# A change to a kernel

A Trainium2 kernel in raw Bass. Each change is traced through the code before it is run; then its result is given, and at the end why.

## The inputs

From the reference program:

~~~python
kernel_name = 'mk_xattn_seq_d1_seqx_r2_da25b8'
~~~

The reference program's inputs, by name, type and shape:

~~~text
x: float32 [4, 2048, 512]
ctx_1024: float32 [4, 77, 512]
mask_BxSxS2_bk1: bool [4, 2048, 77]
L0_xattn_wq: float32 [512, 512]
L0_xattn_wk: float32 [512, 512]
L0_xattn_wv: float32 [512, 512]
L0_xattn_wo: float32 [512, 512]
L0_xattn_gamma: float32 [512]
L0_xattn_beta: float32 [512]
~~~

## The kernel

This version passes the check below.

~~~python
import numpy as np
import concourse.bass as bass
from concourse import mybir
from contextlib import ExitStack
P = 128
NB, LQ, D, H, HD, LK = 4, 2048, 512, 16, 32, 77
KT = D // P
T = NB * LQ // P
NBLK = T // 4
TB = LQ // P
GW = 4 * LK
NG = 4
HH = H // 2
KM = 64
KR = 16
SCALE = float(np.float32(1.0) / np.sqrt(np.float32(HD)))
EPS = 1e-5
MASKED = -3.0e38
XR = 2
NX = 3
YS = 2
STEPS = [(t, 4, half) for t in range(0, T - 4, 4) for half in range(2)]
STEPS += [(t, 2, half) for t in (T - 4, T - 2) for half in range(2)]
STEP_OF = {(t + r, half): e for e, (t, n, half) in enumerate(STEPS) for r in range(n)}
E = len(STEPS)
FIRST = {t: STEP_OF[t - 4, 0] for t in range(4, T - 4, 4)}
SECOND = {t: STEP_OF[t - 5, 1] for t in range(5, T - 4, 4)}
LAG = 5
LAST = T - 8
VFIN = T - 6
def slot(o):
    return o % 2 if o < LAST else 2 + o - LAST
def consts(o):
    return 3 * o if o < VFIN else 3 * VFIN + 2 * (o - VFIN)
def cross_attention_layernorm(nc, x, xT, ctxT, mask, wq, wk, wv, wo, gamma, beta, out):
    f32, f32r, u8 = mybir.dt.float32, mybir.dt.float32r, mybir.dt.uint8
    ALU = mybir.AluOpType
    ACT = mybir.ActivationFunctionType
    AX = mybir.AxisListType
    x_v = x.rearrange("(t p) d -> t p d", p=P)
    out_v = out.rearrange("(t p) d -> t p d", p=P)
    def w_v(w):
        return w.rearrange("(k p) n -> p k n", p=P)
    ctx = ExitStack()
    with ctx:
        def sb(name, shape, dt=f32):
            return ctx.enter_context(nc.sbuf_tensor(name, shape, dt))
        def sem(name):
            return ctx.enter_context(nc.semaphore(name))
        wqh = sb("wqh", [P, KT, D], f32r)
        wql = sb("wql", [P, KT, D], f32r)
        woh = sb("woh", [P, KT, D], f32r)
        wol = sb("wol", [P, KT, D], f32r)
        kh = sb("kh", [P, NG, NB, GW], f32r)
        kl = sb("kl", [P, NG, NB, GW], f32r)
        vm = sb("vm", [P, NB, 2, 4, HD])
        vr = sb("vr", [P, NB, 2, 4, HD])
        msk = sb("msk", [P, 2, TB, LK], u8)
        poison = sb("poison", [P, T])
        pf = sb("pf", [P, 2, TB])
        gam = sb("gam", [P, D])
        bet = sb("bet", [P, D])
        ident = sb("ident", [P, P])
        mhalf = sb("mhalf", [P, 1])
        xraw = sb("xraw", [P, NX, D])
        xh = sb("xh", [P, 2, KT, D], f32r)
        xl = sb("xl", [P, 2, KT, D], f32r)
        pr = sb("pr", [P, H, LK])
        pn = sb("pn", [P, 2, 5, P])
        nm = sb("nm", [P, 2, H])
        sm = sb("sm", [P, 2, H])
        rec = sb("rec", [P, 2, H])
        ptr = sb("ptr", [P, 2, 5, D])
        xres = sb("xres", [P, XR, D])
        st = sb("st", [P, 2 + T - LAST, 6])
        mv = sb("mv", [P, 2 + T - LAST, 2])
        rs = sb("rs", [P, 2 + T - LAST, 3])
        ql0 = sb("ql0", [P, NG, D], f32r)
        ql1 = sb("ql1", [P, NG, D], f32r)
        wv_sb = sb("wv_sb", [P, KT, D])
        with ExitStack() as start:
            def early(name, shape):
                return start.enter_context(nc.sbuf_tensor(name, shape, f32))
            wk_sb = early("wk_sb", [P, KT, D])
            wq_raw = early("wq_raw", [P, KT, D])
            wo_raw = early("wo_raw", [P, KT, D])
            ctx_sb = early("ctx_sb", [P, KT, NB * LK])
            vs = early("vs", [P, NB, 2, 4, 2, HD])
        qh0 = sb("qh0", [P, NG, D], f32r)
        qh1 = sb("qh1", [P, NG, D], f32r)
        z = sb("z", [P, 2, D])
        y = sb("y", [P, YS, D])
        ah = sb("ah", [P, NG, D], f32r)
        al = sb("al", [P, NG, D], f32r)
        qh, ql = (qh0, qh1), (ql0, ql1)
        def z_of(o):
            return z[:, o % 2] if o < VFIN else wv_sb[:, o - VFIN] if o < VFIN + KT else xraw[:, o - VFIN - KT]
        def y_of(o):
            return y[:, o % YS] if o < LAST else z_of(o)
        bank = [ctx.enter_context(nc.psum_tensor(f"bank{i}", [P, 512], f32)) for i in range(8)]
        SB, PTB, AVB, MB = bank[0:2], bank[2:4], bank[4:6], bank[6:8]
        d_k = [sem(f"d_k{k}") for k in range(KT)]
        d_wq = [sem(f"d_wq{k}") for k in range(KT)]
        d_wv, d_wo = (sem(n) for n in ("d_wv", "d_wo"))
        d_vm = [sem(f"d_vm{i}") for i in range(2)]
        d_msk, d_gb = [sem(f"d_msk{i}") for i in range(2)], sem("d_gb")
        d_xt = [sem(f"d_xt{i}") for i in range(NX)]
        d_xr = [sem(f"d_xr{i}") for i in range(XR)]
        d_y = [sem(f"d_y{i}") for i in range(YS)]
        d_end = sem("d_end")
        p_k, p_v, p_q, p_s, p_tp, p_pv, p_o = (
            sem(n) for n in ("p_k", "p_v", "p_q", "p_s", "p_tp", "p_pv", "p_o"))
        a_w, a_k, a_v, a_xh, a_qh, a_pt, a_exp, a_ah, a_ap = (
            sem(n) for n in ("a_w", "a_k", "a_v", "a_xh", "a_qh", "a_pt", "a_exp", "a_ah", "a_ap"))
        v_z, v_w, v_k, v_pf, v_ps, v_ql, v_st, v_max, v_sum, v_rec, v_al, v_res, v_bs, v_bn, v_y = (
            sem(n) for n in ("v_z", "v_w", "v_k", "v_pf", "v_ps", "v_ql", "v_st", "v_max", "v_sum", "v_rec",
                             "v_al", "v_res", "v_bs", "v_bn", "v_y"))
        g_z, g_vz, g_id, g_xl, g_norm, g_c, g_ap, g_y = (
            sem(n) for n in ("g_z", "g_vz", "g_id", "g_xl", "g_norm", "g_c", "g_ap", "g_y"))
        misc = [("q", i) for i in range(4)]
        for t in range(T):
            o = [("o", t - LAG)] if t >= LAG else []
            q = [("q", t + 4)] if t + 4 < T else []
            misc += q + o if t in SECOND else o + q
        misc += [("o", o) for o in range(T - LAG, T)]
        place = {use: n for n, use in enumerate(misc)}
        def misc_bank(use):
            return MB[place[use] % 2]
        def misc_free(pe, use):
            n = place[use] - 2
            if n < 0:
                return
            kind, i = misc[n]
            reader = {"q": v_ql, "o": v_res}[kind]
            pe.wait_ge(reader, i + 1)
        def av_bank(e, gi):
            return (SB if e == E - 1 else AVB)[gi]
        def columns(e):
            t, n, _ = STEPS[e]
            return slice((t % 4) * P, (t % 4 + n) * P)
        block = ctx.enter_context(nc.Block())
        @block.sync
        def _(sp):
            for k in range(KT):
                sp.dma_start(ctx_sb[:, k, :], ctxT[:, k, :]).then_inc(d_k[k], 16)
                sp.dma_start(wk_sb[:, k, :], w_v(wk)[:, k, :]).then_inc(d_k[k], 16)
            def load_slice(n):
                if n >= NX:
                    sp.wait_ge(g_xl, n - NX + 1)
                sp.dma_start(xraw[:, n % NX, :], xT[n // KT, :, n % KT, :]).then_inc(d_xt[n % NX], 16)
            def load_res(t):
                if t >= XR:
                    sp.wait_ge(v_res, t - XR + 1)
                sp.dma_start(xres[:, t % XR], x_v[t]).then_inc(d_xr[t % XR], 16)
            def load_mask(b):
                if b >= 2:
                    sp.wait_ge(v_st, NG * TB * (b - 1))
                    sp.wait_ge(v_ps, b - 1)
                sp.dma_start(msk[:, b % 2].rearrange("p t k -> p (t k)"),
                             mask[:, b * TB * LK:(b + 1) * TB * LK]).then_inc(d_msk[b % 2], 16)
            def place_v(b0, b1, done):
                bs = slice(b0, b1)
                for e in range(2):
                    sp.dma_start(vm[KM * e:KM * e + KM, bs].rearrange("p b h s d -> p (b h s) d"),
                                 vs[0:KM, bs, :, :, e, :].rearrange("p b h s d -> p (b h s) d")).then_inc(done, 16)
                    for s in range(4):
                        row = KM * e + KR * s
                        sp.dma_start(vr[row + KM + KR - LK:row + KR, bs, :, s, :].rearrange("p b h d -> p (b h) d"),
                                     vs[KM:LK, bs, :, s, e, :].rearrange("p b h d -> p (b h) d")).then_inc(done, 16)
            for k in range(KT):
                sp.dma_start(wq_raw[:, k, :], w_v(wq)[:, k, :]).then_inc(d_wq[k], 16)
                load_slice(k)
            sp.dma_start(wv_sb[:], w_v(wv)).then_inc(d_wv, 16)
            load_mask(0)
            for n in range(4, 8):
                load_slice(n)
            sp.dma_start(wo_raw[:], w_v(wo)).then_inc(d_wo, 16)
            for t in range(XR):
                load_res(t)
            sp.dma_start(gam[:], gamma.partition_broadcast(P)).then_inc(d_gb, 16)
            sp.dma_start(bet[:], beta.partition_broadcast(P)).then_inc(d_gb, 16)
            load_mask(1)
            for n in range(8, 10):
                load_slice(n)
            for t in range(T + 3):
                if t + 10 < 4 * NBLK:
                    load_slice(t + 10)
                if t == 1:
                    sp.wait_ge(g_vz, 1)
                    sp.wait_ge(a_v, 1)
                    place_v(0, 1, d_vm[0])
                if t == 3:
                    sp.wait_ge(a_v, NB)
                    place_v(1, NB, d_vm[1])
                if t in (TB + 1, 2 * TB + 1):
                    load_mask(t // TB + 1)
                o = t - LAG - 2
                if 0 <= o < LAST:
                    sp.wait_ge(g_y, o + 1)
                    sp.dma_start(out_v[o], y_of(o)).then_inc(d_y[o % YS], 16)
                if 0 <= t - LAG < T - XR:
                    load_res(t - LAG + XR)
            for o in range(LAST, T):
                if o < VFIN:
                    sp.wait_ge(g_y, o + 1)
                else:
                    sp.wait_ge(v_y, 2 * (o - VFIN + 1))
                sp.dma_start(out_v[o], y_of(o)).then_inc(d_end, 16)
            for i in range(YS):
                sp.wait_ge(d_y[i], 16 * len(range(i, LAST, YS)))
            sp.wait_ge(d_end, 16 * (T - LAST))
        @block.tensor
        def _(pe):
            for k in range(KT):
                pe.wait_ge(d_k[k], 32)
                for g in range(NG):
                    mm = nc.tensor.matmul(bank[g][:, 0:NB * LK], wk_sb[:, k, g * P:(g + 1) * P], ctx_sb[:, k, :],
                                          start=(k == 0), stop=(k == KT - 1))
                    if k == KT - 1:
                        mm.then_inc(p_k, 1)
            def project_v(b):
                if b == 0:
                    pe.wait_ge(d_wv, 16)
                if b >= 2:
                    pe.wait_ge(a_v, b - 1)
                for k in range(KT):
                    last = nc.tensor.matmul(AVB[b % 2][0:LK, :], ctx_sb[:, k, b * LK:(b + 1) * LK], wv_sb[:, k, :],
                                            start=(k == 0), stop=(k == KT - 1))
                last.then_inc(p_v, 1)
            def project_q(i):
                blk, m = i // 4, i % 4
                misc_free(pe, ("q", i))
                if i >= 4:
                    pe.wait_ge(g_xl, 4 * (blk + 1))
                o = misc_bank(("q", i))
                n = 0
                for k in range(KT):
                    if i == 0:
                        pe.wait_ge(v_w, k + 1)
                        pe.wait_ge(g_xl, k + 1)
                    for w, s in ((wqh, xh), (wqh, xl), (wql, xh)):
                        last = nc.tensor.matmul(o[:], w[:, k, m * P:(m + 1) * P], s[:, blk % 2, k, :],
                                                start=(n == 0), stop=(n == 3 * KT - 1))
                        n += 1
                last.then_inc(p_q, 1)
            def scores(t, groups):
                blk, r = t // 4, t % 4
                for g in groups:
                    i = NG * t + g
                    if t == 0:
                        pe.wait_ge(v_k, 4 * g + 4)
                    pe.wait_ge(v_ql, 4 * blk + g + 1)
                    if i >= 2:
                        pe.wait_ge(v_st, i - 1)
                    o = SB[i % 2][:, 0:GW]
                    for n, (w, s) in enumerate(((qh, kh), (qh, kl), (ql, kh))):
                        last = nc.tensor.matmul(o, w[blk % 2][:, g, r * P:(r + 1) * P], s[:, g, t // TB, :],
                                                start=(n == 0), stop=(n == 2))
                    last.then_inc(p_s, 1)
            def transpose_p(t, half):
                n = 2 * t + half
                pe.wait_ge(g_norm, n + 1)
                if n >= 1:
                    pe.wait_ge(a_pt, n)
                for s in range(4):
                    last = nc.tensor.transpose(PTB[0][:, s * P:(s + 1) * P], pn[:, half, s, :], ident[:])
                last.then_inc(p_tp, 1)
                nc.tensor.transpose(PTB[1][:, 0:P], pn[:, half, 4, :], ident[:]).then_inc(p_tp, 1)
            def weigh_v(e):
                t, n, half = STEPS[e]
                b, cols = t // TB, columns(e)
                if e == 0:
                    pe.wait_ge(d_vm[0], 160)
                    pe.wait_ge(d_vm[1], 160)
                pe.wait_ge(a_pt, 2 * (t + n - 1) + half + 1)
                if e == 0:
                    pe.wait_ge(a_v, NB)
                elif e < E - 1:
                    pe.wait_ge(v_al, 2 * e)
                else:
                    pe.wait_ge(v_st, NG * T)
                for v, first in ((vm, True), (vr, False)):
                    for j in range(4):
                        for gi in range(2):
                            rows = slice(KM * gi, KM * gi + KM)
                            c = j if first else 4
                            mm = nc.tensor.matmul(av_bank(e, gi)[HD * j:HD * (j + 1), 0:n * P], v[rows, b, half, j, :],
                                                  ptr[rows, half, c, cols], start=first, stop=not first)
                            if not first and j == 3:
                                mm.then_inc(p_pv, 1)
            def project_o(t):
                r = t % 4
                misc_free(pe, ("o", t))
                o = misc_bank(("o", t))
                n = 0
                for k in range(KT):
                    pe.wait_ge(v_al, 2 * STEP_OF[t, k // 2] + k % 2 + 1)
                    for w, s in ((ah, woh), (ah, wol), (al, woh)):
                        last = nc.tensor.matmul(o[:], w[:, k, r * P:(r + 1) * P], s[:, k, :],
                                                start=(n == 0), stop=(n == 3 * KT - 1))
                        n += 1
                last.then_inc(p_o, 1)
            for i in range(4):
                project_q(i)
            for t in range(T - 4):
                scores(t, (0, 1))
                if t == 0:
                    project_v(0)
                if t == 1:
                    pe.wait_ge(g_id, 2)
                if t in SECOND:
                    project_q(t + 4)
                    weigh_v(SECOND[t])
                elif t >= LAG:
                    project_o(t - LAG)
                if t >= 1:
                    transpose_p(t - 1, 0)
                scores(t, (2, 3))
                if t < 3:
                    project_v(t + 1)
                if t in SECOND:
                    if t == LAG:
                        pe.wait_ge(a_w, KT + 1)
                        pe.wait_ge(v_w, KT + 1)
                    project_o(t - LAG)
                else:
                    project_q(t + 4)
                if t in FIRST:
                    weigh_v(FIRST[t])
                if t >= 1:
                    transpose_p(t - 1, 1)
            scores(T - 4, (0, 1))
            project_o(T - 9)
            transpose_p(T - 5, 0)
            scores(T - 4, (2, 3))
            weigh_v(E - 6)
            transpose_p(T - 5, 1)
            scores(T - 3, (0, 1))
            transpose_p(T - 4, 0)
            weigh_v(E - 5)
            scores(T - 3, (2, 3))
            transpose_p(T - 4, 1)
            project_o(T - 8)
            project_o(T - 7)
            scores(T - 2, (0, 1))
            transpose_p(T - 3, 0)
            scores(T - 2, (2, 3))
            project_o(T - 6)
            transpose_p(T - 3, 1)
            scores(T - 1, (0, 1))
            weigh_v(E - 4)
            transpose_p(T - 2, 0)
            scores(T - 1, (2, 3))
            project_o(T - 5)
            weigh_v(E - 3)
            transpose_p(T - 2, 1)
            transpose_p(T - 1, 0)
            project_o(T - 4)
            transpose_p(T - 1, 1)
            weigh_v(E - 2)
            project_o(T - 3)
            weigh_v(E - 1)
            project_o(T - 2)
            project_o(T - 1)
        @block.scalar
        def _(act):
            def keep(dst, src):
                return nc.scalar.activation(dst, src, ACT.Copy)
            def keep_x(n):
                act.wait_ge(d_xt[n % NX], 16 * (n // NX + 1))
                if n // KT >= 2:
                    act.wait_ge(p_q, 4 * (n // KT - 1))
                keep(xh[:, n // KT % 2, n % KT, :], xraw[:, n % NX, :]).then_inc(a_xh, 1)
            def keep_q(i):
                blk, m = i // 4, i % 4
                act.wait_ge(p_q, i + 1)
                if i == 4:
                    act.wait_ge(v_w, KT)
                if blk >= 2:
                    act.wait_ge(p_s, 4 * NG * (blk - 1))
                keep(qh[blk % 2][:, m, :], misc_bank(("q", i))[:]).then_inc(a_qh, 1)
            def keep_pt(t, half):
                n = 2 * t + half
                cols = slice((t % 4) * P, (t % 4 + 1) * P)
                act.wait_ge(p_tp, 2 * n + 1)
                if t >= 4:
                    act.wait_ge(p_pv, 2 * STEP_OF[t // 4 * 4 - 4, half] + 2)
                keep(ptr[:, half, 0:4, cols], PTB[0][:].rearrange("p (c q) -> p c q", c=4))
                act.wait_ge(p_tp, 2 * n + 2)
                keep(ptr[:, half, 4, cols], PTB[1][:, 0:P]).then_inc(a_pt, 1)
            def exps(t, half):
                act.wait_ge(v_max, 2 * t + half + 1)
                for h in range(HH * half, HH * half + HH):
                    s = pr[:, h, :]
                    last = nc.scalar.activation(s, s, ACT.Exp, bias=nm[:, t % 2, h:h + 1], scale=1.0)
                last.then_inc(a_exp, 1)
            def keep_a(e):
                t, n, half = STEPS[e]
                for gi in range(2):
                    act.wait_ge(p_pv, 2 * e + gi + 1)
                    if t >= 4:
                        act.wait_ge(p_o, t + n - 4)
                    keep(ah[:, 2 * half + gi, columns(e)], av_bank(e, gi)[:, 0:n * P]).then_inc(a_ah, 1)
            def standardise(o):
                e = slot(o)
                act.wait_ge(g_c, consts(o) + 3)
                if YS <= o < LAST:
                    act.wait_ge(d_y[o % YS], 16 * (o // YS))
                nc.scalar.activation(y_of(o), z_of(o), ACT.Identity, bias=rs[:, e, 2:3],
                                     scale=rs[:, e, 1:2]).then_inc(a_ap, 1)
            def keep_k(g):
                act.wait_ge(p_k, g + 1)
                for j in range(4):
                    rows = slice(32 * j, 32 * j + 32)
                    nc.scalar.activation(kh[rows, g, :, j * LK:(j + 1) * LK],
                                         bank[g][rows, 0:NB * LK].rearrange("p (b k) -> p b k", b=NB), ACT.Copy,
                                         scale=SCALE).then_inc(a_k, 1)
            def keep_v(b):
                act.wait_ge(p_v, b + 1)
                keep(vs[0:LK, b].rearrange("p h s e d -> p (h s e d)"), AVB[b % 2][0:LK, :]).then_inc(a_v, 1)
            for k in range(KT):
                act.wait_ge(d_wq[k], 16)
                keep(wqh[:, k, :], wq_raw[:, k, :]).then_inc(a_w, 1)
                keep_x(k)
            act.wait_ge(v_z, 1)
            keep_k(0)
            keep_k(1)
            keep_q(0)
            keep_k(2)
            keep_q(1)
            keep_k(3)
            keep_x(4)
            keep_q(2)
            for n in range(5, 8):
                keep_x(n)
            keep_q(3)
            act.wait_ge(d_wo, 16)
            keep(woh[:], wo_raw[:]).then_inc(a_w, 1)
            for t in range(T - 4):
                if t >= 1 and t - 1 not in SECOND:
                    keep_q(t + 3)
                if t - 1 in FIRST:
                    keep_a(FIRST[t - 1])
                if t >= 2:
                    keep_pt(t - 2, 1)
                if t + 8 < 4 * NBLK:
                    keep_x(t + 8)
                if t > LAG:
                    standardise(t - LAG - 1)
                exps(t, 0)
                if t < 3:
                    keep_v(t)
                if t in SECOND:
                    keep_q(t + 4)
                    keep_a(SECOND[t])
                if t >= 1:
                    keep_pt(t - 1, 0)
                if t == 2:
                    keep_v(3)
                exps(t, 1)
            keep_q(T - 1)
            keep_pt(T - 6, 1)
            standardise(T - 10)
            exps(T - 4, 0)
            keep_pt(T - 5, 0)
            exps(T - 4, 1)
            keep_a(E - 6)
            keep_pt(T - 5, 1)
            standardise(T - 9)
            exps(T - 3, 0)
            keep_pt(T - 4, 0)
            keep_a(E - 5)
            exps(T - 3, 1)
            keep_pt(T - 4, 1)
            standardise(T - 8)
            exps(T - 2, 0)
            keep_pt(T - 3, 0)
            exps(T - 2, 1)
            standardise(T - 7)
            keep_pt(T - 3, 1)
            exps(T - 1, 0)
            keep_a(E - 4)
            keep_pt(T - 2, 0)
            exps(T - 1, 1)
            keep_a(E - 3)
            keep_pt(T - 2, 1)
            keep_pt(T - 1, 0)
            keep_pt(T - 1, 1)
            keep_a(E - 2)
            keep_a(E - 1)
        @block.vector
        def _(dve):
            nc.vector.memset(kh[:].bitcast(f32), 0.0).then_inc(v_z, 1)
            def low_k(g):
                for j in range(4):
                    rows = slice(32 * j, 32 * j + 32)
                    dve.wait_ge(a_k, 4 * g + j + 1)
                    nc.vector.scalar_tensor_tensor(
                        out=kl[rows, g, :, j * LK:(j + 1) * LK],
                        in0=bank[g][rows, 0:NB * LK].rearrange("p (b k) -> p b k", b=NB), scalar=SCALE,
                        in1=kh[rows, g, :, j * LK:(j + 1) * LK].bitcast(f32), op0=ALU.mult,
                        op1=ALU.subtract).then_inc(v_k, 1)
            def mask_all(b):
                ts = slice(b * TB, (b + 1) * TB)
                nc.vector.tensor_reduce(pf[:, 0], msk[:, b % 2], AX.X, ALU.min).then_inc(v_pf, 1)
                dve.wait_ge(v_pf, 2 * b + 1)
                nc.vector.tensor_scalar(pf[:, 1], pf[:, 0], MASKED, 10.0, ALU.mult, ALU.mult).then_inc(v_pf, 1)
                dve.wait_ge(v_pf, 2 * b + 2)
                nc.vector.tensor_tensor(poison[:, ts], pf[:, 1], pf[:, 1], ALU.subtract).then_inc(v_ps, 1)
            def low_q(i):
                blk, m = i // 4, i % 4
                dve.wait_ge(a_qh, i + 1)
                nc.vector.tensor_tensor(ql[blk % 2][:, m, :], misc_bank(("q", i))[:],
                                        qh[blk % 2][:, m, :].bitcast(f32), ALU.subtract).then_inc(v_ql, 1)
            def mask_max(t, half):
                b = t // TB
                if half == 0:
                    dve.wait_ge(d_msk[b % 2], 16 * (b // 2 + 1))
                if t >= 1:
                    dve.wait_ge(g_norm, 2 * (t - 1) + half + 1)
                for g in (2 * half, 2 * half + 1):
                    i = NG * t + g
                    dve.wait_ge(p_s, i + 1)
                    nc.vector.scalar_tensor_tensor(
                        out=pr[:, 4 * g:4 * g + 4, :],
                        in0=msk[:, b % 2, t % TB, :].unsqueeze(1).broadcast_to([P, 4, LK]), scalar=MASKED,
                        in1=SB[i % 2][:, 0:GW].rearrange("p (h k) -> p h k", h=4),
                        op0=ALU.mult, op1=ALU.add).then_inc(v_st, 1)
                dve.wait_ge(v_st, NG * t + 2 * half + 2)
                nc.vector.tensor_reduce(nm[:, t % 2, HH * half:HH * half + HH], pr[:, HH * half:HH * half + HH, :],
                                        AX.X, ALU.max, negate=True).then_inc(v_max, 1)
            def row_sums(t, half):
                hs = slice(HH * half, HH * half + HH)
                n = 2 * t + half + 1
                dve.wait_ge(a_exp, n)
                nc.vector.tensor_reduce(sm[:, t % 2, hs], pr[:, hs, :], AX.X, ALU.add).then_inc(v_sum, 1)
                dve.wait_ge(v_sum, n)
                nc.vector.reciprocal(rec[:, t % 2, hs], sm[:, t % 2, hs]).then_inc(v_rec, 1)
            def low_a(e):
                t, n, half = STEPS[e]
                for gi in range(2):
                    g, cols = 2 * half + gi, columns(e)
                    dve.wait_ge(a_ah, 2 * e + gi + 1)
                    nc.vector.tensor_tensor(al[:, g, cols], av_bank(e, gi)[:, 0:n * P], ah[:, g, cols].bitcast(f32),
                                            ALU.subtract).then_inc(v_al, 1)
            def residual(o):
                e = slot(o)
                dve.wait_ge(p_o, o + 1)
                dve.wait_ge(d_xr[o % XR], 16 * (o // XR + 1))
                if 2 <= o < VFIN:
                    dve.wait_ge(a_ap, o - 1)
                nc.vector.tensor_tensor(z_of(o), misc_bank(("o", o))[:], xres[:, o % XR, :],
                                        ALU.add).then_inc(v_res, 1)
                dve.wait_ge(v_res, o + 1)
                nc.vector.bn_stats(st[:, e], z_of(o)).then_inc(v_bs, 1)
                dve.wait_ge(v_bs, o + 1)
                nc.vector.bn_aggr(mv[:, e], st[:, e]).then_inc(v_bn, 1)
            def finish_1(o):
                dve.wait_ge(v_bn, o + 1)
                nc.vector.scalar_tensor_tensor(out=y_of(o), in0=z_of(o), scalar=mv[:, slot(o), 0:1], in1=gam[:],
                                               op0=ALU.subtract, op1=ALU.mult).then_inc(v_y, 1)
            def finish_2(o):
                dve.wait_ge(v_y, 2 * (o - VFIN) + 1)
                dve.wait_ge(g_c, consts(o) + 2)
                nc.vector.scalar_tensor_tensor(out=y_of(o), in0=y_of(o), scalar=rs[:, slot(o), 1:2], in1=bet[:],
                                               op0=ALU.mult, op1=ALU.add).then_inc(v_y, 1)
            for k in range(KT):
                dve.wait_ge(a_w, k + 1)
                nc.vector.tensor_tensor(wql[:, k, :], wq_raw[:, k, :], wqh[:, k, :].bitcast(f32),
                                        ALU.subtract).then_inc(v_w, 1)
            dve.wait_ge(g_z, 1)
            low_k(0)
            low_k(1)
            low_q(0)
            low_k(2)
            low_q(1)
            low_k(3)
            low_q(2)
            low_q(3)
            for t in range(T - 4):
                if t >= 1:
                    row_sums(t - 1, 1)
                if t in SECOND:
                    low_a(FIRST[t - 1])
                mask_max(t, 0)
                if t == 0:
                    dve.wait_ge(a_w, KT + 1)
                    nc.vector.tensor_tensor(wol[:], wo_raw[:], woh[:].bitcast(f32), ALU.subtract).then_inc(v_w, 1)
                if t >= 1 and t - 1 not in SECOND:
                    low_q(t + 3)
                if t in SECOND:
                    low_q(t + 4)
                    low_a(SECOND[t])
                mask_max(t, 1)
                row_sums(t, 0)
                if t >= LAG:
                    residual(t - LAG)
                if t % TB == 2:
                    mask_all(t // TB)
            row_sums(T - 5, 1)
            mask_max(T - 4, 0)
            low_q(T - 1)
            mask_max(T - 4, 1)
            row_sums(T - 4, 0)
            residual(T - 9)
            row_sums(T - 4, 1)
            low_a(E - 6)
            mask_max(T - 3, 0)
            low_a(E - 5)
            mask_max(T - 3, 1)
            row_sums(T - 3, 0)
            residual(T - 8)
            row_sums(T - 3, 1)
            mask_max(T - 2, 0)
            residual(T - 7)
            mask_max(T - 2, 1)
            row_sums(T - 2, 0)
            residual(T - 6)
            row_sums(T - 2, 1)
            mask_max(T - 1, 0)
            mask_max(T - 1, 1)
            row_sums(T - 1, 0)
            low_a(E - 4)
            row_sums(T - 1, 1)
            low_a(E - 3)
            finish_1(T - 6)
            finish_2(T - 6)
            residual(T - 5)
            finish_1(T - 5)
            residual(T - 4)
            finish_2(T - 5)
            finish_1(T - 4)
            low_a(E - 2)
            finish_2(T - 4)
            low_a(E - 1)
            residual(T - 3)
            finish_1(T - 3)
            finish_2(T - 3)
            residual(T - 2)
            finish_1(T - 2)
            finish_2(T - 2)
            residual(T - 1)
            finish_1(T - 1)
            finish_2(T - 1)
        @block.gpsimd
        def _(pool):
            nc.gpsimd.memset(kl[:].bitcast(f32), 0.0).then_inc(g_z, 1)
            nc.gpsimd.memset(mhalf[:], -0.5)
            nc.gpsimd.memset(ident[:], 0.0).then_inc(g_id, 1)
            pool.wait_ge(g_id, 1)
            nc.gpsimd.affine_select(out=ident[:], in_=ident[:], compare_op=ALU.not_equal, fill=1.0, base=0,
                                    pattern=[[-1, P]], channel_multiplier=1).then_inc(g_id, 1)
            nc.gpsimd.memset(vr[:], 0.0).then_inc(g_vz, 1)
            def low_x(n):
                pool.wait_ge(a_xh, n + 1)
                if n // KT >= 2:
                    pool.wait_ge(p_q, 4 * (n // KT - 1))
                nc.gpsimd.tensor_tensor(xl[:, n // KT % 2, n % KT, :], xraw[:, n % NX, :],
                                        xh[:, n // KT % 2, n % KT, :].bitcast(f32), ALU.subtract).then_inc(g_xl, 1)
            def normalise(t, half):
                hs = slice(HH * half, HH * half + HH)
                pool.wait_ge(v_rec, 2 * t + half + 1)
                if t >= 1:
                    pool.wait_ge(p_tp, 2 * (2 * (t - 1) + half) + 2)
                nc.gpsimd.tensor_tensor(pn[:, half, 0:4, :].rearrange("p s (e k) -> p (s e) k", e=2), pr[:, hs, 0:KM],
                                        rec[:, t % 2, hs].unsqueeze(2).broadcast_to([P, HH, KM]), ALU.mult)
                nc.gpsimd.tensor_tensor(pn[:, half, 4, :].rearrange("p (e s k) -> p s e k", e=2, s=4),
                                        pr[:, hs, LK - KR:LK].rearrange("p (s e) k -> p s e k", e=2),
                                        rec[:, t % 2, hs].rearrange("p (s e) -> p s e", e=2).unsqueeze(3)
                                        .broadcast_to([P, 4, 2, KR]), ALU.mult).then_inc(g_norm, 1)
            def deviation(o):
                e = slot(o)
                pool.wait_ge(v_ps, o // TB + 1)
                pool.wait_ge(v_bn, o + 1)
                if 2 <= o < LAST:
                    pool.wait_ge(a_ap, o - 1)
                nc.gpsimd.tensor_scalar(rs[:, e, 0:1], mv[:, e, 1:2], EPS, poison[:, o:o + 1], ALU.add,
                                        ALU.add).then_inc(g_c, 1)
                pool.wait_ge(g_c, consts(o) + 1)
                nc.gpsimd.tensor_tensor(rs[:, e, 1:2], rs[:, e, 0:1], mhalf[:], ALU.pow).then_inc(g_c, 1)
                if o < VFIN:
                    pool.wait_ge(g_c, consts(o) + 2)
                    nc.gpsimd.tensor_scalar(rs[:, e, 2:3], mv[:, e, 0:1], -1.0, rs[:, e, 1:2], ALU.mult,
                                            ALU.mult).then_inc(g_c, 1)
            def gain_and_shift(o):
                pool.wait_ge(a_ap, o + 1)
                nc.gpsimd.tensor_tensor(y_of(o), y_of(o), gam[:], ALU.mult).then_inc(g_ap, 1)
                pool.wait_ge(g_ap, o + 1)
                nc.gpsimd.tensor_tensor(y_of(o), y_of(o), bet[:], ALU.add).then_inc(g_y, 1)
            for n in range(8):
                low_x(n)
            for t in range(T - 4):
                if t > LAG:
                    deviation(t - LAG - 1)
                if t >= 1:
                    normalise(t - 1, 1)
                if t == LAG + 2:
                    pool.wait_ge(d_gb, 32)
                if t >= LAG + 2:
                    gain_and_shift(t - LAG - 2)
                if t + 8 < 4 * NBLK:
                    low_x(t + 8)
                normalise(t, 0)
            deviation(T - 10)
            normalise(T - 5, 1)
            gain_and_shift(T - 11)
            normalise(T - 4, 0)
            deviation(T - 9)
            normalise(T - 4, 1)
            gain_and_shift(T - 10)
            normalise(T - 3, 0)
            deviation(T - 8)
            normalise(T - 3, 1)
            gain_and_shift(T - 9)
            deviation(T - 7)
            normalise(T - 2, 0)
            deviation(T - 6)
            normalise(T - 2, 1)
            normalise(T - 1, 0)
            normalise(T - 1, 1)
            gain_and_shift(T - 8)
            deviation(T - 5)
            deviation(T - 4)
            gain_and_shift(T - 7)
            deviation(T - 3)
            deviation(T - 2)
            deviation(T - 1)
def kernel(x, ctx_1024, mask_BxSxS2_bk1, L0_xattn_wq, L0_xattn_wk, L0_xattn_wv, L0_xattn_wo,
           L0_xattn_gamma, L0_xattn_beta):
    import concourse.bacc as bacc
    from concourse.bass_utils import run_bass_kernel_spmd
    nc = bacc.Bacc("TRN2", target_bir_lowering=False, num_devices=1, dynamic_dma_scratch_size=1024)
    c = np.ascontiguousarray
    x2 = np.asarray(x).reshape(NB * LQ, D)
    arrays = {
        "x": c(x2),
        "xT": c(x2.reshape(NBLK, 512, KT, P).transpose(0, 3, 2, 1)),
        "ctxT": c(np.asarray(ctx_1024).reshape(NB * LK, KT, P).transpose(2, 1, 0)),
        "mask": c(np.asarray(mask_BxSxS2_bk1).reshape(T, P, LK).transpose(1, 0, 2).reshape(P, T * LK)),
        "wq": c(L0_xattn_wq), "wk": c(L0_xattn_wk), "wv": c(L0_xattn_wv), "wo": c(np.asarray(L0_xattn_wo).reshape(2, 4, 2, HD, D).transpose(0, 2, 1, 3, 4).reshape(D, D)),
        "gamma": c(L0_xattn_gamma), "beta": c(L0_xattn_beta),
    }
    args = [nc.dram_tensor(n, a.shape, mybir.dt.from_np(a.dtype), kind="ExternalInput").ap() for n, a in arrays.items()]
    out = nc.dram_tensor("out", [NB * LQ, D], mybir.dt.float32, kind="ExternalOutput").ap()
    cross_attention_layernorm(nc, *args, out)
    r = run_bass_kernel_spmd(nc, [arrays], core_ids=[0])
    return r.results[0]["out"].reshape(NB, LQ, D)
~~~

## The check

Each version is built for the chip and then run in the instruction-level simulator with its race detector on. The run must end, and the outputs must be finite and agree with the reference within bounds. A version can fail by a data race, a semaphore race, a deadlock, NaN or inf, wrong values, a read of memory that it has not written, or a refusal by the build. The simulator fills memory that was never written with NaN and refuses most reads of bytes that still belong to an earlier tile. The race detector takes semaphore waits and drains, with what follows from them, as order. Queue order serves between TensorE's matmuls and transposes, except in the row-tile case below; on another engine it does not order a compute instruction's write after an earlier compute instruction's read, whatever the distance. It also counts as data races, when nothing orders them, two engines on one PSUM bank and 32-partition quadrant, reads included; two matmuls from different row tiles of one tiling mode into one bank and quadrant; and two Pool instructions in which different Q7 cores both read or both write the same 16 partitions, the cores being counted from each operand's start partition. A wait on an engine's compute instruction covers its earlier compute instructions. Most reads of SBUF or PSUM bytes last written under another tensor's name are refused, padding included.

## Change 1, to the kernel above

~~~diff
--- before.py
+++ after.py
@@ -9,6 +9,7 @@
 NBLK = T // 4
 TB = LQ // P
 GW = 4 * LK
+PW = 2 * LK
 NG = 4
 HH = H // 2
 KM = 64
@@ -26,6 +27,8 @@
 FIRST = {t: STEP_OF[t - 4, 0] for t in range(4, T - 4, 4)}
 SECOND = {t: STEP_OF[t - 5, 1] for t in range(5, T - 4, 4)}
 LAG = 5
+def q_after(t):
+    return (4,) if t == 0 else (5, 6) if t == 1 else (t + 5,) if t < T - 5 else ()
 LAST = T - 8
 VFIN = T - 6
 def slot(o):
@@ -51,8 +54,8 @@
         wql = sb("wql", [P, KT, D], f32r)
         woh = sb("woh", [P, KT, D], f32r)
         wol = sb("wol", [P, KT, D], f32r)
-        kh = sb("kh", [P, NG, NB, GW], f32r)
-        kl = sb("kl", [P, NG, NB, GW], f32r)
+        kh = sb("kh", [P, NG, 2, NB, PW], f32r)
+        kl = sb("kl", [P, NG, 2, NB, PW], f32r)
         vm = sb("vm", [P, NB, 2, 4, HD])
         vr = sb("vr", [P, NB, 2, 4, HD])
         msk = sb("msk", [P, 2, TB, LK], u8)
@@ -63,38 +66,40 @@
         ident = sb("ident", [P, P])
         mhalf = sb("mhalf", [P, 1])
         xraw = sb("xraw", [P, NX, D])
-        xh = sb("xh", [P, 2, KT, D], f32r)
-        xl = sb("xl", [P, 2, KT, D], f32r)
+        with ExitStack() as split:
+            xh = split.enter_context(nc.sbuf_tensor("xh", [P, 2, KT, D], f32r))
+            xl = split.enter_context(nc.sbuf_tensor("xl", [P, 2, KT, D], f32r))
+        zt = sb("zt", [P, 4 * KT, D])
         pr = sb("pr", [P, H, LK])
         pn = sb("pn", [P, 2, 5, P])
         nm = sb("nm", [P, 2, H])
         sm = sb("sm", [P, 2, H])
         rec = sb("rec", [P, 2, H])
         ptr = sb("ptr", [P, 2, 5, D])
-        xres = sb("xres", [P, XR, D])
         st = sb("st", [P, 2 + T - LAST, 6])
         mv = sb("mv", [P, 2 + T - LAST, 2])
         rs = sb("rs", [P, 2 + T - LAST, 3])
-        ql0 = sb("ql0", [P, NG, D], f32r)
-        ql1 = sb("ql1", [P, NG, D], f32r)
-        wv_sb = sb("wv_sb", [P, KT, D])
+        qth = sb("qth", [P, 2, D], f32r)
+        qtl = sb("qtl", [P, D], f32r)
+        qx0 = sb("qx0", [P, NG, 2, D], f32r)
         with ExitStack() as start:
             def early(name, shape):
                 return start.enter_context(nc.sbuf_tensor(name, shape, f32))
             wk_sb = early("wk_sb", [P, KT, D])
             wq_raw = early("wq_raw", [P, KT, D])
+            wv_sb = early("wv_sb", [P, KT, D])
             wo_raw = early("wo_raw", [P, KT, D])
+            vs = early("vs", [P, NB, 2, 4, 2, HD])
             ctx_sb = early("ctx_sb", [P, KT, NB * LK])
-            vs = early("vs", [P, NB, 2, 4, 2, HD])
-        qh0 = sb("qh0", [P, NG, D], f32r)
-        qh1 = sb("qh1", [P, NG, D], f32r)
+        qx1 = sb("qx1", [P, NG, 2, D], f32r)
+        ah = sb("ah", [P, NG, D], f32r)
+        al = sb("al", [P, NG, D], f32r)
         z = sb("z", [P, 2, D])
         y = sb("y", [P, YS, D])
-        ah = sb("ah", [P, NG, D], f32r)
-        al = sb("al", [P, NG, D], f32r)
-        qh, ql = (qh0, qh1), (ql0, ql1)
+        xres = sb("xres", [P, XR, D])
+        qx = (qx0, qx1)
         def z_of(o):
-            return z[:, o % 2] if o < VFIN else wv_sb[:, o - VFIN] if o < VFIN + KT else xraw[:, o - VFIN - KT]
+            return z[:, o % 2] if o < VFIN else zt[:, o - VFIN]
         def y_of(o):
             return y[:, o % YS] if o < LAST else z_of(o)
         bank = [ctx.enter_context(nc.psum_tensor(f"bank{i}", [P, 512], f32)) for i in range(8)]
@@ -104,6 +109,7 @@
         d_wv, d_wo = (sem(n) for n in ("d_wv", "d_wo"))
         d_vm = [sem(f"d_vm{i}") for i in range(2)]
         d_msk, d_gb = [sem(f"d_msk{i}") for i in range(2)], sem("d_gb")
+        d_kd, d_qx = sem("d_kd"), [sem(f"d_qx{m}") for m in range(NG)]
         d_xt = [sem(f"d_xt{i}") for i in range(NX)]
         d_xr = [sem(f"d_xr{i}") for i in range(XR)]
         d_y = [sem(f"d_y{i}") for i in range(YS)]
@@ -120,7 +126,7 @@
         misc = [("q", i) for i in range(4)]
         for t in range(T):
             o = [("o", t - LAG)] if t >= LAG else []
-            q = [("q", t + 4)] if t + 4 < T else []
+            q = [("q", i) for i in q_after(t)]
             misc += q + o if t in SECOND else o + q
         misc += [("o", o) for o in range(T - LAG, T)]
         place = {use: n for n, use in enumerate(misc)}
@@ -167,22 +173,56 @@
                         row = KM * e + KR * s
                         sp.dma_start(vr[row + KM + KR - LK:row + KR, bs, :, s, :].rearrange("p b h d -> p (b h) d"),
                                      vs[KM:LK, bs, :, s, e, :].rearrange("p b h d -> p (b h) d")).then_inc(done, 16)
+            def pair_k(g):
+                for k, done, n in ((kh, a_k, 4 * g + 4), (kl, v_k, 4 * g + 4)):
+                    sp.wait_ge(done, n)
+                    for u in range(2):
+                        here, there = slice(64 * u, 64 * u + 64), slice(64 - 64 * u, 128 - 64 * u)
+                        sp.dma_start(k[there, g, u].rearrange("p b k -> p (b k)").bitcast(f32),
+                                     k[here, g, u].rearrange("p b k -> p (b k)").bitcast(f32)).then_inc(d_kd, 16)
+            def stack_q(i):
+                blk, m = i // 4, i % 4
+                if blk >= 2:
+                    sp.wait_ge(p_s, 4 * NG * (blk - 1))
+                sp.wait_ge(a_qh, i + 1)
+                for u in range(2):
+                    rows = slice(64 * u, 64 * u + 64)
+                    sp.dma_start(qx[blk % 2][rows, m, u].bitcast(f32), qth[rows, i % 2].bitcast(f32)).then_inc(d_qx[m], 16)
+                sp.wait_ge(v_ql, i + 1)
+                for u in range(2):
+                    here, there = slice(64 * u, 64 * u + 64), slice(64 - 64 * u, 128 - 64 * u)
+                    sp.dma_start(qx[blk % 2][there, m, u].bitcast(f32), qtl[here].bitcast(f32)).then_inc(d_qx[m], 16)
             for k in range(KT):
                 sp.dma_start(wq_raw[:, k, :], w_v(wq)[:, k, :]).then_inc(d_wq[k], 16)
                 load_slice(k)
             sp.dma_start(wv_sb[:], w_v(wv)).then_inc(d_wv, 16)
             load_mask(0)
-            for n in range(4, 8):
-                load_slice(n)
             sp.dma_start(wo_raw[:], w_v(wo)).then_inc(d_wo, 16)
-            for t in range(XR):
-                load_res(t)
             sp.dma_start(gam[:], gamma.partition_broadcast(P)).then_inc(d_gb, 16)
             sp.dma_start(bet[:], beta.partition_broadcast(P)).then_inc(d_gb, 16)
             load_mask(1)
-            for n in range(8, 10):
-                load_slice(n)
+            load_slice(4)
+            pair_k(0)
+            load_slice(5)
+            pair_k(1)
+            stack_q(0)
+            load_slice(6)
+            pair_k(2)
+            stack_q(1)
+            pair_k(3)
+            load_slice(7)
+            stack_q(2)
+            stack_q(3)
+            load_slice(8)
+            load_slice(9)
             for t in range(T + 3):
+                if t == 1:
+                    stack_q(4)
+                if t == 2:
+                    stack_q(5)
+                    stack_q(6)
+                if 3 <= t < T - 4:
+                    stack_q(t + 4)
                 if t + 10 < 4 * NBLK:
                     load_slice(t + 10)
                 if t == 1:
@@ -192,6 +232,8 @@
                 if t == 3:
                     sp.wait_ge(a_v, NB)
                     place_v(1, NB, d_vm[1])
+                    for r in range(XR):
+                        load_res(r)
                 if t in (TB + 1, 2 * TB + 1):
                     load_mask(t // TB + 1)
                 o = t - LAG - 2
@@ -248,14 +290,15 @@
                 for g in groups:
                     i = NG * t + g
                     if t == 0:
-                        pe.wait_ge(v_k, 4 * g + 4)
-                    pe.wait_ge(v_ql, 4 * blk + g + 1)
+                        pe.wait_ge(d_kd, 16 * 4 * NG)
+                    pe.wait_ge(d_qx[g], 64 * (blk + 1))
                     if i >= 2:
                         pe.wait_ge(v_st, i - 1)
-                    o = SB[i % 2][:, 0:GW]
-                    for n, (w, s) in enumerate(((qh, kh), (qh, kl), (ql, kh))):
-                        last = nc.tensor.matmul(o, w[blk % 2][:, g, r * P:(r + 1) * P], s[:, g, t // TB, :],
-                                                start=(n == 0), stop=(n == 2))
+                    for u in range(2):
+                        for k in (kh, kl):
+                            last = nc.tensor.matmul(SB[i % 2][:, u * PW:(u + 1) * PW],
+                                                    qx[blk % 2][:, g, u, r * P:(r + 1) * P], k[:, g, u, t // TB, :],
+                                                    start=(k is kh), stop=(k is kl))
                     last.then_inc(p_s, 1)
             def transpose_p(t, half):
                 n = 2 * t + half
@@ -309,7 +352,7 @@
                 if t == 1:
                     pe.wait_ge(g_id, 2)
                 if t in SECOND:
-                    project_q(t + 4)
+                    project_q(t + 5)
                     weigh_v(SECOND[t])
                 elif t >= LAG:
                     project_o(t - LAG)
@@ -324,7 +367,8 @@
                         pe.wait_ge(v_w, KT + 1)
                     project_o(t - LAG)
                 else:
-                    project_q(t + 4)
+                    for i in q_after(t):
+                        project_q(i)
                 if t in FIRST:
                     weigh_v(FIRST[t])
                 if t >= 1:
@@ -372,13 +416,11 @@
                     act.wait_ge(p_q, 4 * (n // KT - 1))
                 keep(xh[:, n // KT % 2, n % KT, :], xraw[:, n % NX, :]).then_inc(a_xh, 1)
             def keep_q(i):
-                blk, m = i // 4, i % 4
                 act.wait_ge(p_q, i + 1)
-                if i == 4:
-                    act.wait_ge(v_w, KT)
-                if blk >= 2:
-                    act.wait_ge(p_s, 4 * NG * (blk - 1))
-                keep(qh[blk % 2][:, m, :], misc_bank(("q", i))[:]).then_inc(a_qh, 1)
+                if i >= 2:
+                    act.wait_ge(v_ql, i - 1)
+                    act.wait_ge(d_qx[(i - 2) % 4], 64 * ((i - 2) // 4 + 1))
+                keep(qth[:, i % 2, :], misc_bank(("q", i))[:]).then_inc(a_qh, 1)
             def keep_pt(t, half):
                 n = 2 * t + half
                 cols = slice((t % 4) * P, (t % 4 + 1) * P)
@@ -412,7 +454,7 @@
                 act.wait_ge(p_k, g + 1)
                 for j in range(4):
                     rows = slice(32 * j, 32 * j + 32)
-                    nc.scalar.activation(kh[rows, g, :, j * LK:(j + 1) * LK],
+                    nc.scalar.activation(kh[rows, g, j // 2, :, j % 2 * LK:(j % 2 + 1) * LK],
                                          bank[g][rows, 0:NB * LK].rearrange("p (b k) -> p b k", b=NB), ACT.Copy,
                                          scale=SCALE).then_inc(a_k, 1)
             def keep_v(b):
@@ -437,8 +479,9 @@
             act.wait_ge(d_wo, 16)
             keep(woh[:], wo_raw[:]).then_inc(a_w, 1)
             for t in range(T - 4):
-                if t >= 1 and t - 1 not in SECOND:
-                    keep_q(t + 3)
+                if t - 1 not in SECOND:
+                    for i in q_after(t - 1):
+                        keep_q(i)
                 if t - 1 in FIRST:
                     keep_a(FIRST[t - 1])
                 if t >= 2:
@@ -451,14 +494,13 @@
                 if t < 3:
                     keep_v(t)
                 if t in SECOND:
-                    keep_q(t + 4)
+                    keep_q(t + 5)
                     keep_a(SECOND[t])
                 if t >= 1:
                     keep_pt(t - 1, 0)
                 if t == 2:
                     keep_v(3)
                 exps(t, 1)
-            keep_q(T - 1)
             keep_pt(T - 6, 1)
             standardise(T - 10)
             exps(T - 4, 0)
@@ -496,9 +538,9 @@
                     rows = slice(32 * j, 32 * j + 32)
                     dve.wait_ge(a_k, 4 * g + j + 1)
                     nc.vector.scalar_tensor_tensor(
-                        out=kl[rows, g, :, j * LK:(j + 1) * LK],
+                        out=kl[rows, g, j // 2, :, j % 2 * LK:(j % 2 + 1) * LK],
                         in0=bank[g][rows, 0:NB * LK].rearrange("p (b k) -> p b k", b=NB), scalar=SCALE,
-                        in1=kh[rows, g, :, j * LK:(j + 1) * LK].bitcast(f32), op0=ALU.mult,
+                        in1=kh[rows, g, j // 2, :, j % 2 * LK:(j % 2 + 1) * LK].bitcast(f32), op0=ALU.mult,
                         op1=ALU.subtract).then_inc(v_k, 1)
             def mask_all(b):
                 ts = slice(b * TB, (b + 1) * TB)
@@ -508,10 +550,11 @@
                 dve.wait_ge(v_pf, 2 * b + 2)
                 nc.vector.tensor_tensor(poison[:, ts], pf[:, 1], pf[:, 1], ALU.subtract).then_inc(v_ps, 1)
             def low_q(i):
-                blk, m = i // 4, i % 4
                 dve.wait_ge(a_qh, i + 1)
-                nc.vector.tensor_tensor(ql[blk % 2][:, m, :], misc_bank(("q", i))[:],
-                                        qh[blk % 2][:, m, :].bitcast(f32), ALU.subtract).then_inc(v_ql, 1)
+                if i >= 1:
+                    dve.wait_ge(d_qx[(i - 1) % 4], 64 * ((i - 1) // 4 + 1))
+                nc.vector.tensor_tensor(qtl[:], misc_bank(("q", i))[:], qth[:, i % 2, :].bitcast(f32),
+                                        ALU.subtract).then_inc(v_ql, 1)
             def mask_max(t, half):
                 b = t // TB
                 if half == 0:
@@ -586,10 +629,11 @@
                 if t == 0:
                     dve.wait_ge(a_w, KT + 1)
                     nc.vector.tensor_tensor(wol[:], wo_raw[:], woh[:].bitcast(f32), ALU.subtract).then_inc(v_w, 1)
-                if t >= 1 and t - 1 not in SECOND:
-                    low_q(t + 3)
+                if t - 1 not in SECOND:
+                    for i in q_after(t - 1):
+                        low_q(i)
                 if t in SECOND:
-                    low_q(t + 4)
+                    low_q(t + 5)
                     low_a(SECOND[t])
                 mask_max(t, 1)
                 row_sums(t, 0)
@@ -599,7 +643,6 @@
                     mask_all(t // TB)
             row_sums(T - 5, 1)
             mask_max(T - 4, 0)
-            low_q(T - 1)
             mask_max(T - 4, 1)
             row_sums(T - 4, 0)
             residual(T - 9)
~~~

### Trace

1. The diff, in order.
 - Constants: `PW` = 154, and `q_after(t)`, the list of q projections for trip t.
 - `kh`/`kl` reshaped to [P, NG, 2, NB, PW], same bytes.
 - SBUF layout: `zt` over `xh`/`xl`; `qth`, `qtl`, `qx0`, `qx1` replace `qh*`/`ql*`; `wv_sb` becomes early; `xres` moves late; `z_of` uses `zt`.
 - Semaphores `d_kd`, `d_qx[4]`; the `misc` list uses `q_after`.
 - SP: `pair_k`, `stack_q`, reordered loads, `load_res` at t == 3.
 - PE: `scores` waits `d_kd`/`d_qx` and issues four matmuls; q projections run one trip earlier.
 - ACT: `keep_q` writes `qth[:, i % 2]`; its loop guard changes; `keep_k` indices change.
 - DVE: `low_k` indices, `low_q` into `qtl`, loop guard, final `low_q(T - 1)` removed.

2. Space. Permanent bytes up to `mhalf`: 32768 + 39424 + 8192 + 2464 + 256 + 128 + 4096 + 512 + 32 = 87872. With xraw 6144, zt 32768, pr 4928, pn 5120, nm/sm/rec 384, ptr 20480, st/mv/rs about 480, qth/qtl 6144 and qx0 16384, the sum is 180704. The early group is 5 × 8192 + 4928 = 45888; the late group is 45056. The peak is about 226592 of 229376 − 1024 = 228352. By the same count the old peak was about 227808. It fits.

3. Overlays.
 - `qx1` lies on `wk_sb` and `wq_raw`. Its first writer, `stack_q(4)`, waits `a_qh` 5. ACT reached that after `v_ql` 3, and DVE's `wql` reads precede `low_q(2)`; the projections are covered by `p_q`. Closed.
 - `ah` on `wv_sb`: `weigh_v(0)` waits `a_v` NB. Closed.
 - `al` on `wo_raw`: `low_a(0)` follows the chain `v_rec` → `g_norm` → `p_tp` → `a_pt` → `p_pv` → `a_ah`, and `v_rec` covers the earlier `wol` subtraction. Closed.
 - `z`/`y` on `vs`: `residual(0)` needs `p_o`, after PE's `d_vm` waits of 160 each (2 × 5 × 16). Closed.
 - `xres` on `ctx_sb`: loaded after `sp.wait_ge(a_v, NB)`. Closed.
 - `zt` on `xh`: `residual(T-6)` waits `p_o`, after every q projection, and writes each row before reading it. Closed.

4. Scores arithmetic. For u = 0, heads 0 and 1 are in rows 0..63 of `kh[:, g, 0]`; `pair_k` copies them to rows 64..127. `qx` holds high q in the matching rows and low q in the other rows. Products with `kh` and `kl` sum to (qh + ql)(kh + kl). Column u·154 + (j % 2)·77 = 77j agrees with `pr`. The u = 1 start clears written-bits of the bank, but the u = 0 group is already complete, so its data stays (the Trainium skill, PSUM page: only bits are cleared). The value is right.

5. `d_kd`: per g, two tensors × two halves × 16 = 64, times four = 256 = `16 * 4 * NG`. Zeroing precedes the copies through `v_z` and `g_z`. Closed. The DMAs have f32 on both sides through `bitcast`, so no cast arises on SP.

6. Prefix order on SP. `load_slice(4)` needs `g_xl` 2; `pair_k(0)` needs `a_k` 4 and `v_k` 4; `stack_q(0)` needs `a_qh` 1, then `v_ql` 1. `load_slice(7)` needs `g_xl` 5, which `keep_x(4)` feeds from slice 4, already loaded. `stack_q(3)` needs `keep_q(3)`, behind `keep_x(5..7)`, whose slices are already issued. No cycle. After the prefix `a_qh` = 4, `v_ql` = 4, and each `d_qx` reaches 64.

7. Does `q_after` give each index once? For t = 0: (4,); t = 1: (5, 6); t = 2: (7,); t = 3: (8,); t = 57 gives 62, t = 58 gives 63, t = 59 gives (). As `misc` and PE call it, from t = 0, every index 4..63 appears once and in one order.

8. ACT and DVE call it with t − 1. The old guard `if t >= 1 and t - 1 not in SECOND` became `if t - 1 not in SECOND:`. What does trip t = 0 get? −1 is not in `SECOND`, and `q_after(-1)` passes both equality tests to reach `(t + 5,) if t < T - 5`, which is (4,). So ACT runs `keep_q(4)` at t = 0. At t = 1, `q_after(0)` is (4,) again, so `keep_q(4)` runs twice; `low_q(4)` likewise on DVE.

9. Does the first extra call hang? ACT waits `p_q` 5. PE at t = 0 issues scores (0, 1), `project_v(0)`, then scores (2, 3), which need `v_st` 1 and 2 from `mask_max(0, 0)`. DVE places that before its `low_q(4)`. Then `project_v(1)` and `project_q(4)` run, with `v_ql` 3 and `g_xl` 8 available. `p_q` reaches 5, `keep_q(4)` sets `a_qh` = 5, and `low_q(4)` sets `v_ql` = 5. No hang.

10. The second calls. ACT's second `keep_q(4)` waits `p_q` 5, `v_ql` 3 and `d_qx[2]` 64, all long met, and writes `qth[:, 0, :]`. SP's `stack_q(4)` at t = 1 waits `a_qh` 5, met by the first call, and its DMA reads `qth[rows, 0]`. Neither ACT wait covers that DMA, whose increments go to `d_qx[0]`; the DMA does not wait for the second write. The two accesses to `qth` slot 0 are unordered.

11. DVE's second `low_q(4)` also waits `a_qh` 5, already met, and `d_qx[3]` 64. It reads `qth[:, 0]`, which ACT may be rewriting, and writes `qtl` without waiting for `d_qx[0]` 128, while `stack_q(4)` may be reading `qtl`. `project_q(6)` uses the same misc bank as q 4 (places 4 and 6) and waits only `v_ql` 5, met by the first call, so PE's write is unordered against DVE's second read of that bank.

12. Afterwards `a_qh` and `v_ql` are each one ahead: `stack_q(5)` waits `a_qh` 6, which the second `keep_q(4)` supplies, so its DMA can read `qth[:, 1]` still holding q 3 while `keep_q(5)` writes it. Wrong values would follow, but later than the race. Counts are too high rather than too low, so waits pass early instead of blocking. Each of the two semaphores is still raised by one engine in order.

13. Remaining places: `keep_x(12)` waits `p_q` 8, given at t = 2; q 8 at t = 3 needs `g_xl` 12 and `keep_x(11)` runs in ACT's trip 3. The `qx` reuse wait 16(blk − 1) equals the scores of block blk − 2. These hold.

14. Ranking: the unordered access to `qth`/`qtl` around the duplicate `keep_q(4)`/`low_q(4)` exists on every schedule and comes first, in trip 1; unordered use of the misc bank follows, and wrong scores are its consequence. Space, overlays and the prefix close. The forecast is a data race.

Verdict before the run: it fails with a data race (chance of passing: 3 in 100).

### Result

The version failed with a data race.

~~~text
RaceCondition: Single-core race (core 0)
WRITE(qth) without proper synchronization with prior op READ(qth) that updates d_qx0 to 80, but this WRITE only waited on d_qx0 >= 64. The prior op is SDMA packets on HWDGE queue of SP (qSPDynamicHW) engines 0,1,2,3,4,5,6,7,8,9,10,11,12,13,14,15 (#61 on engine 0).
Prior Instruction I-138 :  SP DMACopy wait:S[a_qh]>=5 out=[dt.float32@qx1_set:[[4096, 64], [1, 512]]] in=[dt.float32@qth_set:[[1024, 64], [1, 512]]] queue=qSPDynamicHW mode=Copy oob_is_err=True cce_op=AluOpType.bypass single_packet=False ant_dge_precooked=False  update:S[d_qx0]+=16
Current Instruction I-6113 : ACT Activation wait:S[d_qx2]>=64 out=[dt.float32r@qth_set:[[1024, 128], [1, 512]]] in=[dt.float32@bank6_set:[[512, 128], [1, 512]], 0, 1, 0] func=ActivationFunctionType.Copy  update:S[a_qh]++1
~~~

## Trying a fix

Steps 8 and 10 found this. I-6113 is the second `keep_q(4)`, waiting `d_qx2` 64; I-138 is the `stack_q(4)` read of `qth` that takes `d_qx0` to 80. `q_after(-1)` must be empty; mending it there serves ACT and DVE alike.

~~~diff
--- before.py
+++ after.py
@@ -29,5 +29,5 @@
 LAG = 5
 def q_after(t):
-    return (4,) if t == 0 else (5, 6) if t == 1 else (t + 5,) if t < T - 5 else ()
+    return (4,) if t == 0 else (5, 6) if t == 1 else (t + 5,) if 1 < t < T - 5 else ()
 LAST = T - 8
 VFIN = T - 6
~~~

`1 < t` empties only `q_after(-1)`, so ACT and DVE take 4..63 once each, matching PE and `stack_q`. `keep_q(4)` now runs only in trip 1, after `p_q` 5 and `v_ql` 3. `low_q(6)` needs `stack_q(5)`, and `project_q(6)` needs `low_q(4)`; neither closes a cycle. Bytes are unchanged at about 226592. The remaining risk is a later fault in the overlays or SP order that this early race hid, a modest weight. Chance of passing: 86 in 100.

The patched version passed the check.

The pass confirms that the program with `1 < t < T - 5` ends, matches the reference and shows no race in the simulator; the patched version was not run on a chip. The patch cures the fault: with `q_after(-1)` empty, the extra calls are gone. It adds no wait and gives up no overlap and no part of the change. The two loop guards on ACT and DVE, given back `t >= 1`, are another place to mend.

## Why change 1 failed

The waits here take their counts from the index and rely on each index being handled once: a repeated call waits for what its index needs, not for the readers that its own first call released. Before the change `t >= 1` kept ACT and DVE out of the q step in trip 0. A chip could be harmed, since nothing orders the second write after the copy's read; the overview page of the Trainium skill calls unsynchronised access to the same memory a real hazard.

The trace in hindsight. The forecast was right. Step 8 decided it by evaluating `q_after(-1)`, and step 10 named the reported pair.

Step 2's old peak holds as well. The old base was 87872 + 6144 + 32768 + 4928 + 5120 + 384 + 20480 + 4096 + about 480 + 16384 + 8192 = about 186848. The old early group was 24576 + 4928 + 8192 = 37696, giving about 224544, and the old late group (`qh0`, `qh1`, `z`, `y`, `ah`, `al`) was 40960, giving the peak of about 227808.

The patched version's pass bears out the space, the overlays and the prefix order in the simulator.

To carry over. When a loop guard is rewritten around a helper that returns indices, evaluate the helper at the first trip's shifted argument, here −1, and check that each index is consumed as often as it is produced.
